# A change to a kernel

A Trainium2 kernel in raw Bass. Each change is traced through the code before it is run; then its result is given, and at the end why.

## The inputs

From the reference program:

~~~python
kernel_name = 'mk_vit_tower_d1_tok_img1024_r4_8304e5'
~~~

The reference program's inputs, by name, type and shape:

~~~text
x: float32 [32, 3, 128, 128]
L0_tok_W: float32 [768, 256]
L0_attn_W_qkv: float32 [256, 3072]
L0_attn_W_out: float32 [1024, 256]
L0_ffn_ln1_g: float32 [256]
L0_ffn_ln1_b: float32 [256]
L0_ffn_ln2_g: float32 [256]
L0_ffn_ln2_b: float32 [256]
L0_ffn_wq: float32 [256, 256]
L0_ffn_bq: float32 [256]
L0_ffn_wk: float32 [256, 256]
L0_ffn_bk: float32 [256]
L0_ffn_wv: float32 [256, 256]
L0_ffn_bv: float32 [256]
L0_ffn_wo: float32 [256, 256]
L0_ffn_bo: float32 [256]
L0_ffn_gate_w: float32 [256, 8]
L0_ffn_gate_b: float32 [8]
L0_ffn_w1: float32 [8, 256, 1024]
L0_ffn_b1: float32 [8, 1024]
L0_ffn_w2: float32 [8, 1024, 256]
L0_ffn_b2: float32 [8, 256]
~~~

## The kernel

This version passes the check below. Parts that the changes do not touch are left out, as marked.

~~~python
from contextlib import ExitStack
import concourse.bass as bass
from concourse import mybir
from concourse.alu_op_type import AluOpType as ALU
F32 = mybir.dt.float32
I32 = mybir.dt.int32
U32 = mybir.dt.uint32
ACT = mybir.ActivationFunctionType
AX_X = mybir.AxisListType.X
P = 128
IMAGES, CHANNELS, IMG, PATCH = 32, 3, 128, 16
GRID = IMG // PATCH
TOKENS = GRID * GRID
HID = 256
KH = HID // P
FEATURES = CHANNELS * PATCH * PATCH
FT = FEATURES // P
GROUP = 4
GROUPS = IMAGES // GROUP
GT = GROUP * TOKENS
FOLD = FEATURES // TOKENS
BANDS = GROUP * CHANNELS * GRID
FEATURE_LOADS = 16 * 2 * GROUP * CHANNELS
TILES = IMAGES * TOKENS // P
HEADS, D1, D2 = 16, 64, 16
PAIRS = HEADS // 2
HD = HEADS * D1
KO = HD // P
EXPERTS, FFN = 8, 1024
KF = FFN // P
SLOT_TILES = TILES + EXPERTS - 1
EPS = 1e-5
KEPT = 2 * HID + 1
NOBODY = 2 * IMAGES * TOKENS
COLUMNS = {"ln1_g": 0, "ln1_b": 2, "ln2_g": 4, "ln2_b": 6, "bq": 8, "bk": 10, "bv": 12, "b1": 14}
ROWS = 14 + EXPERTS * KF
class Part:
    PHASES = {"start": "n", "first": "cn", "body": "cfn", "final": "cf", "last": "f"}
    def __init__(self, kind, i=None):
        self.kind = kind
        self.i = i
        phases = self.PHASES[kind]
        at = {"start": -1, "first": 0, "body": None if i is None else i + 1, "final": GROUPS - 1, "last": GROUPS}[kind]
        self.c = at if "c" in phases else None
        self.f = at - 1 if "f" in phases else None
        self.n = at + 1 if "n" in phases else None
class Ring:
    def __init__(self, nc, ctx, name, uses):
        self.banks = [ctx.enter_context(nc.psum_tensor(f"{name}{b}", [P, 512], F32)) for b in range(2)]
        self.full = [ctx.enter_context(nc.semaphore(f"{name}{b}_full")) for b in range(2)]
        self.emptied = [ctx.enter_context(nc.semaphore(f"{name}{b}_emptied")) for b in range(2)]
        self.uses = {kind: [u for u in uses if u[1] in phases] for kind, phases in Part.PHASES.items()}
        assert all(len(u) % 2 == 0 for u in self.uses.values())
    def _where(self, kind, step):
        return [u[0] for u in self.uses[kind]].index(step)
    def _count(self, kind, b, n=None):
        mine = self.uses[kind][:n][b::2] if n is not None else self.uses[kind][b::2]
        return len(mine), sum(u[2] for u in mine)
    def _before(self, part, b, which):
        start, first, body, final = (self._count(kind, b)[which] for kind in ("start", "first", "body", "final"))
        return {
            "start": 0,
            "first": start,
            "body": start + first + (0 if part.i is None else part.i) * body,
            "final": start + first + (GROUPS - 2) * body,
            "last": start + first + (GROUPS - 2) * body + final,
        }[part.kind]
    def _at(self, part, step, which, inclusive):
        n = self._where(part.kind, step)
        return self._before(part, n % 2, which) + self._count(part.kind, n % 2, n + inclusive)[which]
    def bank(self, part, step):
        return self.banks[self._where(part.kind, step) % 2]
    def wait_empty(self, engine, part, step):
        value = self._at(part, step, 1, 0)
        if not (isinstance(value, int) and value == 0):
            engine.wait_ge(self.emptied[self._where(part.kind, step) % 2], value)
    def wait_full(self, engine, part, step):
        engine.wait_ge(self.full[self._where(part.kind, step) % 2], self._at(part, step, 0, 1))
    def wait_read(self, engine, part, step):
        engine.wait_ge(self.emptied[self._where(part.kind, step) % 2], self._at(part, step, 1, 1))
    def wait_read_in_previous(self, engine, part, step):
        tails = set()
        for kind in {"body": ("first", "body"), "final": ("body",), "last": ("final",)}[part.kind]:
            n = self._where(kind, step)
            tails.add((n % 2, self._count(kind, n % 2)[1] - self._count(kind, n % 2, n + 1)[1]))
        (b, tail), = tails
        engine.wait_ge(self.emptied[b], self._before(part, b, 1) - tail)
    def full_of(self, part, step):
        return self.full[self._where(part.kind, step) % 2]
    def emptied_of(self, part, step):
        return self.emptied[self._where(part.kind, step) % 2]
def vit_tower(nc, x, tok_w, qkv_w, out_w, ln1_g, ln1_b, ln2_g, ln2_b, wq, bq, wk, bk, wv, bv, wo, bo,
              gate_w, gate_b, w1, b1, w2, b2, out):
    ctx = ExitStack()
    with ctx:
        def sb(name, shape, dt=F32, where=ctx):
            return where.enter_context(nc.sbuf_tensor(name, shape, dt))
        def sem(name):
            return ctx.enter_context(nc.semaphore(name))
        slot_rows = nc.dram_tensor("slot_rows", [SLOT_TILES * P, KEPT], F32, kind="Internal").ap()
        kept_all = sb("kept_all", [P, TILES, KEPT])
        logits_all = sb("logits_all", [P, TILES, EXPERTS])
        bo_row = sb("bo_row", [P, HID])
        gate_b_row = sb("gate_b_row", [P, EXPERTS])
        columns = sb("columns", [P, ROWS])
        identity = sb("identity", [P, P])
        earlier = sb("earlier", [P, P])
# ... lines 108 to 118 left out
        def column(name, k, rows=slice(0, P)):
            return columns[rows, COLUMNS[name] + k:COLUMNS[name] + k + 1]
# ... lines 121 to 137 left out
        probsT = sb("probsT", [P, HEADS, P], where=tower)
        h1 = sb("h1", [P, 2, HID], where=tower)
        z = sb("z", [P, 2, HID], where=tower)
        zT = sb("zT", [P, KH, GT], where=tower)
# ... lines 142 to 157 left out
        hnT = sb("hnT", [P, KH, GT], where=tower)
# ... lines 159 to 196 left out
        r_shift = sb("r_shift", [P, EXPERTS], where=experts)
        r_slot = sb("r_slot", [P, TILES], where=experts)
        r_ended = sb("r_ended", [P, SLOT_TILES, EXPERTS - 1], where=experts)
        r_expert = sb("r_expert", [P, SLOT_TILES], where=experts)
        experts.close()
        turn = Ring(nc, ctx, "turn", [
            ("zT0", "c", 1), ("zT1", "c", 1), ("hnT", "f", 1), ("fpT00", "f", 2), ("fpT01", "f", 2),
            ("fpT10", "f", 2), ("fpT11", "f", 2), ("pT00", "c", 2), ("pT01", "c", 2), ("pT10", "c", 2),
            ("pT11", "c", 2), ("z2T", "f", 1)])
        proj = Ring(nc, ctx, "proj", [
            ("qk0", "c", 1), ("qk1", "c", 1), ("qk2", "c", 1), ("qk3", "c", 1), ("fqk0", "f", 1), ("fqk1", "f", 1),
            ("fv0", "f", 1), ("fv1", "f", 1), ("qk4", "c", 1), ("qk5", "c", 1), ("qk6", "c", 1), ("qk7", "c", 1), ("v00", "c", 1),
            ("v01", "c", 1), ("v10", "c", 1), ("v11", "c", 1), ("wo0", "f", 1), ("wo1", "f", 1), ("out0", "c", 1),
            ("gate0", "f", 1), ("gate1", "f", 1), ("tok0", "n", 1), ("tok1", "n", 1), ("out1", "c", 1)])
        score = Ring(nc, ctx, "score", [("fs0", "f", 1), ("fs1", "f", 1), ("fs2", "f", 1), ("fs3", "f", 1),
                                        ("s0", "c", 1), ("s1", "c", 1), ("s2", "c", 1), ("s3", "c", 1)])
        mix = Ring(nc, ctx, "mix", [("fo0", "f", 1), ("fo1", "f", 1), ("o00", "c", 1), ("o01", "c", 1),
                                    ("o10", "c", 1), ("o11", "c", 1)])
        consts_made = sem("consts_made")
        vectors_landed = sem("vectors_landed")
        columns_ready = sem("columns_ready")
        columns_turned = sem("columns_turned")
        rows_landed = sem("rows_landed")
        tok_w_landed = sem("tok_w_landed")
# ... lines 221 to 232 left out
        norm = {n: {s: sem(f"norm_{n}_{s}") for s in ("stats", "moments", "var_eps", "rstd", "out")}
                for n in ("a", "u", "1", "2")}
# ... lines 235 to 266 left out
        def patches_of(n, half):
            at = n * PATCH * PATCH + 1 - half
            return (features[half * TOKENS:(half + 1) * TOKENS, at:at + PATCH * PATCH],
                    patch_rows[n * GRID:(n + 1) * GRID].rearrange("p j r w -> p j (r w)"))
        def of_image(tile, b):
            return tile[:, b // 2, :, b % 2]
        def per_group(per, group, done):
            return group * per + done
        def features_of(group):
            return per_group(FEATURE_LOADS, group, FEATURE_LOADS - FEATURE_LOADS // GROUP)
        block = ctx.enter_context(nc.Block())
        @block.sync
        def _(sync):
            def load_images(g):
                src = x[bass.ds(g * GROUP, GROUP)].rearrange("b c (i r) w -> (b c i) r w", i=GRID)
                sync.dma_start(image_rows[:], src).then_inc(image_landed, 16)
            def load_features(g, channels):
                sync.wait_ge(patch_rows_ready, g + 1)
                for n in channels:
                    for half in range(2):
                        sync.dma_start(*patches_of(n, half)).then_inc(features_landed, 16)
            load_images(0)
            sync.dma_start(tok_w_sb[:], tok_w.rearrange("(t p) h -> p t h", p=P)).then_inc(tok_w_landed, 16)
            for k in range(KH):
                sync.dma_start(qkv_raw[:, k, :], qkv_w[k * P:(k + 1) * P, :]).then_inc(qkv_landed, 16)
            load_features(0, range((GROUP - 1) * CHANNELS))
            sync.dma_start(out_w_sb[:], out_w.rearrange("(c p) h -> p c h", p=P)).then_inc(out_w_landed, 16)
            def next_group(g):
                sync.wait_ge(image_used, g)
                load_images(g)
                load_features(g, range(GROUP * CHANNELS))
            next_group(1)
            sync.wait_ge(empty_row_made, 2)
            sync.dma_start(slot_rows.rearrange("(s p) h -> p s h", p=P),
                           empty_row[:].unsqueeze(1).broadcast_to([P, SLOT_TILES, KEPT])).then_inc(slots_cleared, 16)
            with sync.Fori(2, GROUPS) as g:
                next_group(g)
            def load_expert(e):
                sync.dma_start(expert_w1[:, e], w1[e].rearrange("(k p) f -> p k f", p=P))\
                    .then_inc(expert_landed[e], 16)
                sync.dma_start(expert_w2[:, e], w2[e].rearrange("(c p) h -> p c h", p=P))\
                    .then_inc(expert_landed[e], 16)
            proj.wait_read(sync, Part("final"), "out1")
            for e in range(EXPERTS - 2):
                load_expert(e)
            score.wait_full(sync, Part("last"), "fs3")
            load_expert(EXPERTS - 2)
            for j in range(2):
                proj.wait_read(sync, Part("last"), f"gate{j}")
            sync.wait_ge(normed_kept, TILES)
            def load_slot_tile(s, buffer):
                sync.dma_start(slot_in[:, buffer], slot_rows[bass.ds(s * P, P), :]).then_inc(slot_in_landed[buffer], 16)
            def next_slot_tile(s, buffer):
                sync.wait_ge(slot_inT_full, s + 1)
                sync.wait_ge(slot_based, s + 1)
                load_slot_tile(s + 2, buffer)
            sync.wait_ge(scattered, 16 * TILES)
            load_slot_tile(0, 0)
            sync.dma_start(b2_rows[:], b2.rearrange("e h -> (e h)").partition_broadcast(P)).then_inc(b2_landed, 16)
            load_slot_tile(1, 1)
            load_expert(EXPERTS - 1)
# ... lines 328 to 370 left out
            def root(n, group):
                _, moments, var_eps, rstd = small[n]
                pool.wait_ge(norm[n]["moments"], per_group(2, group, 2))
                pool.tensor_tensor(var_eps[:], moments[:, :, 1], eps[:], ALU.add).then_inc(norm[n]["var_eps"], 1)
                pool.wait_ge(norm[n]["var_eps"], per_group(1, group, 1))
                pool.tensor_tensor(rstd[:], var_eps[:], minus_half[:], ALU.pow).then_inc(norm[n]["rstd"], 1)
            def scale_probs(n, tile, b, group):
                pool.wait_ge(softmax[n]["rsum"], per_group(GROUP, group, b + 1))
                rows = of_image(tile, b)
                pool.tensor_tensor(rows, rows, soft[n][2][:, b].unsqueeze(2).broadcast_to([P, PAIRS, TOKENS]),
                                   ALU.mult).then_inc(softmax[n]["probs"], 1)
            def bo_to_u(part):
                pool.wait_ge(norm["u"]["out"], per_group(2, part.f, 2))
                for j in range(2):
                    pool.tensor_tensor(u_bo[:, j], u[:, j], bo_row[:], ALU.add).then_inc(u_bo_ready, 1)
# ... lines 386 to 397 left out
            def keep_residual(part):
                for j in range(2):
                    proj.wait_read(pool, part, f"wo{j}")
                    pool.tensor_tensor(kept_all[:, bass.ds(part.f * 2 + j, 1), HID:2 * HID], h2[:, j:j + 1], x2[:, j:j + 1],
                                       ALU.add)\
                        .then_inc(residual_kept, 1)
            def keep_normed(part):
                for j in range(2):
                    pool.wait_ge(norm["2"]["out"], per_group(2, part.f, j + 1))
                    pool.tensor_copy(kept_all[:, bass.ds(part.f * 2 + j, 1), 0:HID], z2[:, j:j + 1]).then_inc(normed_kept, 1)
            def work(part):
                c, f, n = part.c, part.f, part.n
                if f is not None:
                    root("u", f)
                    root("1", f)
                    queries_by_head(part, (0, 1, 2))
                    scale_probs("f", fprobs, 0, f)
                    queries_by_head(part, (3,))
                    scale_probs("f", fprobs, 1, f)
                    bo_to_u(part)
                    scale_probs("f", fprobs, 2, f)
                    scale_probs("f", fprobs, 3, f)
                if c is not None:
                    for b in range(GROUP):
                        scale_probs("c", probs, b, c)
                if f is not None:
                    root("2", f)
                    keep_residual(part)
                    keep_normed(part)
                if n is not None:
                    root("a", n)
# ... lines 429 to 457 left out
            def base(s, buffer, pair):
                e = pool.value_load(expert_of[0:1, bass.ds(s, 1)], min_val=0, max_val=EXPERTS - 1)
                pool.wait_ge(slot_in_landed[buffer], (pair + 1) * 16)
                pool.tensor_tensor(slot_base[:, buffer], slot_in[:, buffer, HID:2 * HID], b2_rows[:, bass.ds(e * HID, HID)],
                                   ALU.add)
                pool.tensor_copy(slot_token[:, buffer:buffer + 1], slot_in[:, buffer, 2 * HID:]).then_inc(slot_based, 1)
            def store(s, buffer):
                pool.wait_ge(slot_based, s + 1)
                pool.wait_ge(slot_out_ready, s + 1)
                pool.tensor_tensor(wait_carrier_pool[:, buffer:buffer + 1], eps[:, 0:1], eps[:, 0:1], ALU.add)
                pool.indirect_dma_start(out=out_rows,
                                        out_offset=bass.IndirectOffsetOnAxis(ap=slot_token[:, buffer:buffer + 1], axis=0),
                                        in_=slot_out[:], in_offset=None, bounds_check=IMAGES * TOKENS - 1,
                                        oob_is_err=False).then_inc(slot_out_stored, 16)
# ... lines 472 to 477 left out
            def slot_tile(s, buffer, pair):
                pool.wait_ge(slot_out_stored, 16 * s)
                pool.tensor_tensor(wait_carrier_pool[:, 2 + buffer:3 + buffer], eps[:, 0:1], eps[:, 0:1], ALU.add)
                base(s + 1, 1 - buffer, pair + 1)
                store(s, buffer)
# ... lines 483 to 489 left out
        def _(dve):
            def stats(n, tile, j):
                dve.bn_stats(small[n][0][:, j], tile[:, j]).then_inc(norm[n]["stats"], 1)
            def moments(n, group):
                dve.wait_ge(norm[n]["stats"], per_group(2, group, 2))
                dve.memset(wait_carrier[:], 0.0)
                for j in range(2):
                    dve.bn_aggr(small[n][1][:, j], small[n][0][:, j]).then_inc(norm[n]["moments"], 1)
            def normed(n, dst, src, group):
                dve.wait_ge(norm[n]["rstd"], per_group(1, group, 1))
                for j in range(2):
                    dve.tensor_scalar(dst[:, j], src[:, j], small[n][1][:, j, 0:1], small[n][3][:, j:j + 1],
                                      ALU.subtract, ALU.mult).then_inc(norm[n]["out"], 1)
            def minus_max(n, tile, b, part, step, group):
                score.wait_full(dve, part, step)
                scores = score.bank(part, step)[:].rearrange("p (h t) -> p h t", h=PAIRS)
                dve.tensor_reduce(soft[n][0][:, b], scores, AX_X, ALU.max).then_inc(softmax[n]["max"], 1)
                dve.wait_ge(softmax[n]["max"], per_group(GROUP, group, b + 1))
                dve.tensor_tensor(of_image(tile, b), scores,
                                  soft[n][0][:, b].unsqueeze(2).broadcast_to([P, PAIRS, TOKENS]), ALU.subtract)\
                    .then_inc(score.emptied_of(part, step), 1)
            def row_sums(n, tile, b, group):
                dve.wait_ge(softmax[n]["exp"], per_group(GROUP, group, b + 1))
                dve.tensor_reduce(soft[n][1][:, b], of_image(tile, b), AX_X, ALU.add)\
                    .then_inc(softmax[n]["sum"], 1)
                dve.wait_ge(softmax[n]["sum"], per_group(GROUP, group, b + 1))
                dve.reciprocal(soft[n][2][:, b], soft[n][1][:, b]).then_inc(softmax[n]["rsum"], 1)
            def from_ring(ring, part, step, dst, src):
                ring.wait_full(dve, part, step)
                dve.tensor_copy(dst, src(ring.bank(part, step))).then_inc(ring.emptied_of(part, step), 1)
            def odd_image_blocks(part, steps, dst):
                for g, step in enumerate(steps):
                    turn.wait_full(dve, part, step)
                    src = turn.bank(part, step)[TOKENS:P].rearrange("p (h t) -> p h t", h=8)
                    dve.tensor_copy(dst[TOKENS:P, 8 * g:8 * g + 8, TOKENS:P], src)\
                        .then_inc(turn.emptied_of(part, step), 1)
            def by_patch(g):
                dve.wait_ge(image_landed, 16 * (g + 1))
                dve.tensor_copy(patch_rows[:], image_rows[:].rearrange("p r (j w) -> p j r w", j=GRID))\
                    .then_inc(patch_rows_ready, 1)
            def qk_out(part, m):
                step = f"qk{m}"
                proj.wait_full(dve, part, step)
                bank = proj.bank(part, step)
                dve.tensor_copy(qkT[:, m].rearrange("p s t -> p (s t)"), bank[:]).then_inc(proj.emptied_of(part, step), 1)
            def h2_out(part, j):
                proj.wait_full(dve, part, f"out{j}")
                dve.wait_ge(h1_moved, per_group(1, part.c, 1))
                dve.tensor_tensor(h2[:, j], proj.bank(part, f"out{j}")[:, 0:HID], h2[:, j], ALU.add)\
                    .then_inc(proj.emptied_of(part, f"out{j}"), 1)
            def work(part):
                c, f, n = part.c, part.f, part.n
                if f is not None:
                    proj.wait_read_in_previous(dve, part, "out1")
                    for j in range(2):
                        stats("u", h2, j)
                    moments("u", f)
                    normed("u", u, h2, f)
                    dve.wait_ge(norm["u"]["out"], per_group(2, f, 2))
                    for j in range(2):
                        stats("1", u, j)
# ... lines 551 to 559 left out
                if f is not None:
# ... lines 561 to 563 left out
                    dve.tensor_scalar(fkT[:, 1], bank[:, GT:2 * GT], column("bk", 1), None, ALU.add)\
                        .then_inc(proj.emptied_of(part, "fqk1"), 1)
                    minus_max("f", fprobs, 0, part, "fs0", f)
                if c is not None:
# ... lines 568 to 599 left out
                if f is not None:
                    mix.wait_full(dve, part, "fo1")
                    for k in range(KH):
                        ins = dve.tensor_scalar(foT[:, 1, k], mix.bank(part, "fo1")[:, k * P:(k + 1) * P], column("bv", k),
                                                None, ALU.add)
                    ins.then_inc(mix.emptied_of(part, "fo1"), 1)
                if c is not None:
                    row_sums("c", probs, 3, c)
                    odd_image_blocks(part, ("pT00", "pT01"), probsT)
                if f is not None:
                    for j in range(2):
                        dve.wait_ge(u_bo_ready, per_group(2, f, j + 1))
                        proj.wait_full(dve, part, f"wo{j}")
                        dve.tensor_tensor(x2[:, j], proj.bank(part, f"wo{j}")[:, 0:HID], u_bo[:, j], ALU.add)\
                            .then_inc(proj.emptied_of(part, f"wo{j}"), 1)
                    for j in range(2):
                        proj.wait_read(dve, part, f"wo{j}")
                        stats("2", x2, j)
                    moments("2", f)
                if c is not None:
                    from_ring(mix, part, "o01", oT[:, 0, KO // 2:], lambda bank: bank[:].rearrange("p (a t) -> p a t", t=P))
                    odd_image_blocks(part, ("pT10", "pT11"), probsT)
                if f is not None:
                    normed("2", z2, x2, f)
                if c is not None:
                    from_ring(mix, part, "o11", oT[:, 1, KO // 2:], lambda bank: bank[:].rearrange("p (a t) -> p a t", t=P))
                    h2_out(part, 0)
                if f is not None:
                    for j in range(2):
                        proj.wait_full(dve, part, f"gate{j}")
                        dve.tensor_tensor(logits_all[:, bass.ds(f * 2 + j, 1)],
                                          proj.bank(part, f"gate{j}")[:, 0:EXPERTS].unsqueeze(1),
                                          gate_b_row[:].unsqueeze(1), ALU.add)\
                            .then_inc(proj.emptied_of(part, f"gate{j}"), 1)
                if n is not None:
                    if c is not None:
                        dve.wait_ge(h1_moved, per_group(1, c, 1))
                    from_ring(proj, part, "tok1", h1[:, 1], lambda bank: bank[:, 0:HID])
                    for j in range(2):
                        proj.wait_read(dve, part, f"tok{j}")
                        stats("a", h1, j)
                    moments("a", n)
                    normed("a", z, h1, n)
                if c is not None:
                    h2_out(part, 1)
            by_patch(0)
            dve.wait_ge(qkv_landed, 32)
            by_kind = qkv_raw[:].rearrange("p k (m c s) -> p k s m c", m=PAIRS, s=3)
            for s in range(2):
                dve.tensor_copy(qk_w[:, 0, :, s], by_kind[:, 0, s])
            dve.tensor_copy(v_w[:, 0].rearrange("p (m c) -> p m c", m=PAIRS), by_kind[:, 0, 2]).then_inc(qkv_sorted, 1)
            work(Part("start"))
# ... lines 652 to 662 left out
            def then(ins):
                steps[0] += 1
                ins.then_inc(route, 1)
                dve.wait_ge(route, steps[0])
            last = Part("last")
            for j in range(2):
                proj.wait_read(dve, last, f"gate{j}")
            dve.wait_ge(normed_kept, TILES)
            by_tile = [P, TILES, EXPERTS]
            ranks_of = iota_expert[:].unsqueeze(1).broadcast_to(by_tile)
            then(dve.tensor_reduce(r_max[:], logits_all[:], AX_X, ALU.max))
            then(dve.tensor_tensor(r_cand[:], logits_all[:], r_max[:].unsqueeze(2).broadcast_to(by_tile), ALU.is_lt))
            then(dve.scalar_tensor_tensor(r_cand[:], r_cand[:], float(EXPERTS), ranks_of, ALU.mult, ALU.add))
# ... lines 676 to 704 left out
            def expert(s):
                return dve.value_load(expert_of[0:1, bass.ds(s, 1)], min_val=0, max_val=EXPERTS - 1)
            def rows_in(s):
                turn_bank = turn.banks[0]
                dve.wait_ge(slot_inT_full, s + 1)
                for k in range(KH):
                    ins = dve.tensor_scalar(slot_inT[:, k], turn_bank[:, k * P:(k + 1) * P], column("ln2_g", k),
                                            column("ln2_b", k), ALU.mult, ALU.add)
                ins.then_inc(slot_inT_ready, 1)
            def mid_half(s):
                dve.wait_ge(mid_full[1], s + 1)
                dve.tensor_copy(mid[:, 512:], proj.banks[1][:]).then_inc(mid_ready[1], 1)
            def biases(s):
                dve.tensor_copy(b1_now[:], columns[:, bass.ds(expert(s) * KF + COLUMNS["b1"], KF)]).then_inc(b1_ready, 1)
            def midT_half(s):
                dve.wait_ge(midT_full[1], s + 1)
                dve.wait_ge(b1_ready, s + 1)
                for n in range(KF // 2):
                    c = KF // 2 + n
                    ins = dve.tensor_scalar(midT[:, c], score.banks[1][:, n * P:(n + 1) * P], b1_now[:, c:c + 1], 0.0,
                                            ALU.add, ALU.max)
                ins.then_inc(midT_ready[1], 1)
            def rows_out(s, buffer, first=False):
                dve.wait_ge(slot_out_full, s + 1)
                dve.wait_ge(slot_based, s + 1)
                if not first:
                    dve.wait_ge(slot_out_stored, s * 16)
                dve.tensor_tensor(slot_out[:], mix.banks[0][:, 0:HID], slot_base[:, buffer], ALU.add)\
                    .then_inc(slot_out_ready, 1)
            def slot_tile(s, buffer, first=False, more=True):
                midT_half(s)
                dve.wait_ge(midT_ready[0], s + 1)
                dve.wait_ge(midT_ready[1], s + 1)
                biases(s + 1)
                mid_half(s + 1)
                if more:
                    rows_in(s + 2)
                rows_out(s, buffer, first)
# ... lines 743 to 754 left out
        def _(act):
            def from_ring(ring, part, step, dst, src):
                ring.wait_full(act, part, step)
                act.activation(dst, src(ring.bank(part, step)), ACT.Copy).then_inc(ring.emptied_of(part, step), 1)
            def exps(n, tile, b, part, step, scale):
                score.wait_read(act, part, step)
                act.activation(of_image(tile, b), of_image(tile, b), ACT.Exp, scale=scale).then_inc(softmax[n]["exp"], 1)
            def even_image_blocks(part, steps, dst):
                for g, step in enumerate(steps):
                    turn.wait_full(act, part, step)
                    src = turn.bank(part, step)[0:TOKENS].rearrange("p (h t) -> p h t", h=8)
                    act.activation(dst[0:TOKENS, 8 * g:8 * g + 8, 0:TOKENS], src, ACT.Copy)\
                        .then_inc(turn.emptied_of(part, step), 1)
            def qk_out(part, m):
                step = f"qk{m}"
                proj.wait_full(act, part, step)
                bank = proj.bank(part, step)
                act.activation(qkT[:, m].rearrange("p s t -> p (s t)"), bank[:], ACT.Copy)\
                    .then_inc(proj.emptied_of(part, step), 1)
            def work(part):
                c, f, n = part.c, part.f, part.n
                if c is not None:
                    for j in range(2):
                        from_ring(turn, part, f"zT{j}", zT[:, :, j * P:(j + 1) * P],
                                  lambda bank: bank[:, 0:HID].rearrange("p (k t) -> p k t", k=KH))
                    qk_out(part, 0)
                    qk_out(part, 2)
                if f is not None:
                    turn.wait_full(act, part, "hnT")
                    for k in range(KH):
                        ins = act.activation(hnT[:, k], turn.bank(part, "hnT")[:, k * GT:(k + 1) * GT], ACT.Identity,
                                             scale=column("ln1_g", k), bias=column("ln1_b", k))
                    ins.then_inc(turn.emptied_of(part, "hnT"), 1)
                    proj.wait_full(act, part, "fqk0")
                    bank = proj.bank(part, "fqk0")
                    act.activation(fq[:, 0], bank[:, 0:GT], ACT.Identity, bias=column("bq", 0))
                    act.activation(fkT[:, 0], bank[:, GT:2 * GT], ACT.Identity, bias=column("bk", 0))\
                        .then_inc(proj.emptied_of(part, "fqk0"), 1)
                    for j in range(2):
                        proj.wait_full(act, part, f"fv{j}")
                        by_pair = proj.bank(part, f"fv{j}")[:, 0:HID].rearrange("p (g s d) -> p g s d", s=2, d=D2)
                        pairs = fv_heads[:, j].rearrange("p (g s) (r d) -> p g s r d", s=2, d=D2)
                        for side in range(2):
                            ins = act.activation(pairs[:, :, side, side], by_pair[:, :, side], ACT.Copy)
                        ins.then_inc(proj.emptied_of(part, f"fv{j}"), 1)
                if c is not None:
                    qk_out(part, 4)
# ... lines 802 to 833 left out
                if f is not None:
                    turn.wait_full(act, part, "z2T")
                    for k in range(KH):
                        ins = act.activation(hn2T[:, k], turn.bank(part, "z2T")[:, k * GT:(k + 1) * GT], ACT.Identity,
                                             scale=column("ln2_g", k), bias=column("ln2_b", k))
                    ins.then_inc(turn.emptied_of(part, "z2T"), 1)
                if c is not None:
                    if f is not None:
                        act.wait_ge(residual_kept, per_group(2, f, 2))
                    act.activation(h2[:], h1[:], ACT.Copy).then_inc(h1_moved, 1)
                    from_ring(mix, part, "o10", oT[:, 1, 0:KO // 2], lambda bank: bank[:].rearrange("p (a t) -> p a t", t=P))
                if n is not None:
                    if c is not None:
                        act.wait_ge(h1_moved, per_group(1, c, 1))
                    from_ring(proj, part, "tok0", h1[:, 0], lambda bank: bank[:, 0:HID])
            act.wait_ge(qkv_landed, 32)
            by_kind = qkv_raw[:].rearrange("p k (m c s) -> p k s m c", m=PAIRS, s=3)
            act.activation(qk_w[:, 1, :, 0], by_kind[:, 1, 0], ACT.Copy)
            act.activation(qk_w[:, 1, :, 1], by_kind[:, 1, 1], ACT.Copy).then_inc(qkv_sorted, 1)
            work(Part("start"))
            act.wait_ge(blocks_zero, 1)
            work(Part("first"))
# ... lines 856 to 861 left out
            def mid_half(s):
                act.wait_ge(mid_full[0], s + 1)
                act.activation(mid[:, 0:512], proj.banks[0][:], ACT.Copy).then_inc(mid_ready[0], 1)
            def midT_half(s):
                act.wait_ge(midT_full[0], s + 1)
                act.wait_ge(b1_ready, s + 1)
                for c in range(KF // 2):
                    ins = act.activation(midT[:, c], score.banks[0][:, c * P:(c + 1) * P], ACT.Relu, bias=b1_now[:, c:c + 1])
                ins.then_inc(midT_ready[0], 1)
# ... lines 871 to 876 left out
        def _(pe):
            def group_of(out_ap, pairs):
                for n, (lhsT, rhs) in enumerate(pairs):
                    ins = pe.matmul(out_ap, lhsT, rhs, start=(n == 0), stop=(n == len(pairs) - 1))
                return ins
            def carry_wait(bank):
                pe.matmul(bank[0:32, 0:2], identity[:, 0:32], identity[:, 0:2], start=True, stop=True)
            def tokens(part):
                if part.kind == "start":
                    pe.wait_ge(last_image_landed, FEATURE_LOADS // GROUP)
                pe.wait_ge(features_landed, features_of(part.n))
                for j in range(2):
                    proj.wait_empty(pe, part, f"tok{j}")
                    group_of(proj.bank(part, f"tok{j}")[:, 0:HID],
                             [(by_token[:, j * P:(j + 1) * P, 2 * t], tok_w_sb[:, t]) for t in range(FT)])\
                        .then_inc(proj.full_of(part, f"tok{j}"), 1)
            def turn_rows(part, step, rows, ready, count):
                turn.wait_empty(pe, part, step)
                for j in range(2):
                    pe.wait_ge(ready, per_group(2, count, j + 1))
                    for k in range(KH):
                        ins = pe.transpose(turn.bank(part, step)[:, k * GT + j * P:k * GT + (j + 1) * P],
                                           rows[:, j, k * P:(k + 1) * P], identity[:])
                ins.then_inc(turn.full_of(part, step), 1)
            def turn_z(part):
                for j in range(2):
                    pe.wait_ge(norm["a"]["out"], per_group(2, part.c, j + 1))
                    turn.wait_empty(pe, part, f"zT{j}")
                    for k in range(KH):
                        ins = pe.transpose(turn.bank(part, f"zT{j}")[:, k * P:(k + 1) * P], z[:, j, k * P:(k + 1) * P],
                                           identity[:])
                        if (j, k) == (0, 0):
                            ins.then_inc(image_used, 1)
                    ins.then_inc(turn.full_of(part, f"zT{j}"), 1)
            def qk(part, m):
                step = f"qk{m}"
                if m == 0:
                    for j in range(2):
                        turn.wait_read(pe, part, f"zT{j}")
                proj.wait_empty(pe, part, step)
                for s in range(2):
                    ins = group_of(proj.bank(part, step)[:, s * GT:(s + 1) * GT],
                                   [(qk_w[:, k, m, s], zT[:, k]) for k in range(KH)])
                ins.then_inc(proj.full_of(part, step), 1)
            def values(part, j):
                for half in range(2):
                    step = f"v{j}{half}"
                    proj.wait_empty(pe, part, step)
                    for k in range(KH):
                        ins = pe.matmul(proj.bank(part, step)[:], zT[:, k, j * P:(j + 1) * P],
                                        v_w[:, k, half * 512:(half + 1) * 512], start=(k == 0), stop=(k == KH - 1))
                    ins.then_inc(proj.full_of(part, step), 1)
            def scores(part, b):
                if b == 0:
# ... lines 931 to 935 left out
                for m in range(PAIRS):
                    for rows in (slice(0, D1), slice(D1, 2 * D1)):
                        ins = pe.matmul(score.bank(part, step)[rows, m * TOKENS:(m + 1) * TOKENS],
                                        qkT[rows, m, 0, b * TOKENS:(b + 1) * TOKENS],
                                        qkT[rows, m, 1, b * TOKENS:(b + 1) * TOKENS], start=True, stop=True)
                ins.then_inc(score.full_of(part, step), 1)
            def fscores(part, b):
                pe.wait_ge(fq_heads_ready, per_group(GROUP * KH, part.f, KH * (b + 1)))
                step = f"fs{b}"
                score.wait_empty(pe, part, step)
                for m in range(KH):
                    for g in range(PAIRS // KH):
                        at = (m * PAIRS // KH + g) * TOKENS
                        ins = pe.matmul(score.bank(part, step)[:, at:at + TOKENS],
                                        fq_heads[:, b % 2, m, 2 * g:2 * g + 2].rearrange("p h t -> p (h t)"),
                                        fkT[:, m, b * TOKENS:(b + 1) * TOKENS], start=True, stop=True)
                ins.then_inc(score.full_of(part, step), 1)
            def turn_probs(part, n, tile, j, group):
                pe.wait_ge(softmax[n]["probs"], per_group(GROUP, group, 2 * j + 2))
                for g in range(2):
                    step = f"{'f' if n == 'f' else ''}pT{j}{g}"
                    turn.wait_empty(pe, part, step)
                    for q in range(4):
                        m = 4 * g + q
                        ins = pe.transpose(turn.bank(part, step)[:, q * P:(q + 1) * P],
                                           tile[:, j, m].rearrange("p b t -> p (b t)"), identity[:])
                    ins.then_inc(turn.full_of(part, step), 1)
            def mix_values(part, j):
                for g in range(2):
                    turn.wait_read(pe, part, f"pT{j}{g}")
                    proj.wait_read(pe, part, f"v{j}{g}")
                for g in range(2):
                    step = f"o{j}{g}"
                    mix.wait_empty(pe, part, step)
                    for n in range(8):
                        h = 8 * g + n
                        rows = slice(h % 2 * D1, (h % 2 + 1) * D1)
                        ins = pe.matmul(mix.bank(part, step)[rows, n // 2 * P:(n // 2 + 1) * P],
                                        v_sb[:, j, h * D1:(h + 1) * D1], probsT[:, h], start=True, stop=True)
                    ins.then_inc(mix.full_of(part, step), 1)
# ... lines 976 to 987 left out
            def fout(part, j):
                mix.wait_read(pe, part, f"fo{j}")
                proj.wait_empty(pe, part, f"wo{j}")
                group_of(proj.bank(part, f"wo{j}")[:, 0:HID], [(foT[:, j, k], wo_sb[:, k]) for k in range(KH)])\
                    .then_inc(proj.full_of(part, f"wo{j}"), 1)
            def out_proj(part, j):
                for g in range(2):
                    mix.wait_read(pe, part, f"o{j}{g}")
                proj.wait_empty(pe, part, f"out{j}")
                group_of(proj.bank(part, f"out{j}")[:, 0:HID], [(oT[:, j, k], out_w_sb[:, k]) for k in range(KO)])\
                    .then_inc(proj.full_of(part, f"out{j}"), 1)
            def fqkv(part):
                turn.wait_read(pe, part, "hnT")
                for m in range(KH):
                    proj.wait_empty(pe, part, f"fqk{m}")
                    for s, weights in enumerate((wq_sb, wk_sb)):
                        ins = group_of(proj.bank(part, f"fqk{m}")[:, s * GT:(s + 1) * GT],
                                       [(weights[:, k, m * P:(m + 1) * P], hnT[:, k]) for k in range(KH)])
                    ins.then_inc(proj.full_of(part, f"fqk{m}"), 1)
                for j in range(2):
                    proj.wait_empty(pe, part, f"fv{j}")
                    group_of(proj.bank(part, f"fv{j}")[:, 0:HID],
                             [(hnT[:, k, j * P:(j + 1) * P], wv_sb[:, k]) for k in range(KH)])\
                        .then_inc(proj.full_of(part, f"fv{j}"), 1)
            def gate(part):
                turn.wait_read(pe, part, "z2T")
                for j in range(2):
                    proj.wait_empty(pe, part, f"gate{j}")
                    group_of(proj.bank(part, f"gate{j}")[:, 0:EXPERTS],
                             [(hn2T[:, k, j * P:(j + 1) * P], gate_w_sb[:, k]) for k in range(KH)])\
                        .then_inc(proj.full_of(part, f"gate{j}"), 1)
            def work(part):
                c, f, n = part.c, part.f, part.n
                if c is not None:
                    turn_z(part)
                    for m in range(3):
                        qk(part, m)
                if f is not None:
                    turn_rows(part, "hnT", z1, norm["1"]["out"], f)
                if c is not None:
                    qk(part, 3)
# ... lines 1029 to 1075 left out
                        pe.wait_ge(out_w_landed, 16)
                    out_proj(part, 0)
                if f is not None:
                    turn_rows(part, "z2T", z2, norm["2"]["out"], f)
                if c is not None:
                    mix_values(part, 1)
                if f is not None:
                    gate(part)
                if n is not None:
                    tokens(part)
                if c is not None:
                    out_proj(part, 1)
            pe.wait_ge(consts_made, 3)
            pe.wait_ge(tok_w_landed, 16)
            work(Part("start"))
            pe.wait_ge(qkv_sorted, 3)
            first = Part("first")
            work(first)
            for g in range(2):
                turn.wait_read(pe, first, f"pT1{g}")
            pe.wait_ge(vectors_landed, 128)
            pe.transpose(turn.banks[0][:, 0:ROWS], vector_rows[:], identity[0:ROWS, 0:ROWS]).then_inc(columns_turned, 1)
            pe.wait_ge(columns_ready, 1)
            pe.wait_ge(small_w_landed, 80)
            with pe.Fori(0, GROUPS - 2) as i:
                work(Part("body", i))
# ... lines 1102 to 1108 left out
            def expert(s):
                return pe.value_load(expert_of[0:1, bass.ds(s, 1)], min_val=0, max_val=EXPERTS - 1)
            def turn_in(s, buffer, pair):
                pe.wait_ge(slot_in_landed[buffer], (pair + 1) * 16)
                for k in range(KH):
                    ins = pe.transpose(turn.banks[0][:, k * P:(k + 1) * P], slot_in[:, buffer, k * P:(k + 1) * P],
                                       identity[:])
                ins.then_inc(slot_inT_full, 1)
            def up(s, e):
                pe.wait_ge(experts_resident, e + 1)
                pe.wait_ge(slot_inT_ready, s + 1)
                for half in range(2):
                    group_of(proj.banks[half][:],
                             [(slot_inT[:, k], expert_w[:, bass.ds(e, 1), k * FFN + half * 512:k * FFN + (half + 1) * 512])
                              for k in range(KH)]).then_inc(mid_full[half], 1)
            def turn_mid(s):
                for half in range(2):
                    pe.wait_ge(mid_ready[half], s + 1)
                    for n in range(KF // 2):
                        at = (half * KF // 2 + n) * P
                        ins = pe.transpose(score.banks[half][:, n * P:(n + 1) * P], mid[:, at:at + P], identity[:])
                    ins.then_inc(midT_full[half], 1)
            def down(s, e):
                for half in range(2):
                    pe.wait_ge(midT_ready[half], s + 1)
                group_of(mix.banks[0][:, 0:HID],
                         [(midT[:, c], expert_w[:, bass.ds(e, 1), KH * FFN + c * HID:KH * FFN + (c + 1) * HID])
                          for c in range(KF)]).then_inc(slot_out_full, 1)
# ... lines 1137 to 1139 left out
            def slot_tile(s, buffer, pair):
                turn_mid(s)
                up(s + 1, expert(s + 1))
                turn_in(s + 2, buffer, pair + 1)
                down(s, expert(s))
# ... lines 1145 to 1153 left out
_INS = ["x", "L0_tok_W", "L0_attn_W_qkv", "L0_attn_W_out", "L0_ffn_ln1_g", "L0_ffn_ln1_b", "L0_ffn_ln2_g",
        "L0_ffn_ln2_b", "L0_ffn_wq", "L0_ffn_bq", "L0_ffn_wk", "L0_ffn_bk", "L0_ffn_wv", "L0_ffn_bv", "L0_ffn_wo",
        "L0_ffn_bo", "L0_ffn_gate_w", "L0_ffn_gate_b", "L0_ffn_w1", "L0_ffn_b1", "L0_ffn_w2", "L0_ffn_b2"]
def kernel(**inputs):
# ... lines 1158 to 1162 left out
    for name in _INS:
        a = np.ascontiguousarray(inputs[name])
        arrays[f"in_{name}"] = a
        args.append(nc.dram_tensor(f"in_{name}", a.shape, mybir.dt.from_np(a.dtype), kind="ExternalInput").ap())
    args.append(nc.dram_tensor("tower_out", (IMAGES, TOKENS, HID), F32, kind="ExternalOutput").ap())
# ... lines 1168 to 1171 left out
~~~

## The check

Each version is built for the chip and then run in the instruction-level simulator with its race detector on. The run must end, and the outputs must be finite and agree with the reference within bounds. A version can fail by a data race, a semaphore race, a deadlock, NaN or inf, wrong values, a read of memory that it has not written, or a refusal by the build. The simulator fills memory that was never written with NaN and refuses most reads of bytes that still belong to an earlier tile.

## Change 1, to the kernel above

~~~diff
--- before.py
+++ after.py
@@ -80,7 +80,7 @@
         engine.wait_ge(self.emptied[self._where(part.kind, step) % 2], self._at(part, step, 1, 1))
     def wait_read_in_previous(self, engine, part, step):
         tails = set()
-        for kind in {"body": ("first", "body"), "final": ("body",), "last": ("final",)}[part.kind]:
+        for kind in {"first": ("start",), "body": ("first", "body"), "final": ("body",), "last": ("final",)}[part.kind]:
             n = self._where(kind, step)
             tails.add((n % 2, self._count(kind, n % 2)[1] - self._count(kind, n % 2, n + 1)[1]))
         (b, tail), = tails
@@ -200,18 +200,18 @@
         r_expert = sb("r_expert", [P, SLOT_TILES], where=experts)
         experts.close()
         turn = Ring(nc, ctx, "turn", [
-            ("zT0", "c", 1), ("zT1", "c", 1), ("hnT", "f", 1), ("fpT00", "f", 2), ("fpT01", "f", 2),
+            ("hnT", "f", 1), ("fpT00", "f", 2), ("fpT01", "f", 2),
             ("fpT10", "f", 2), ("fpT11", "f", 2), ("pT00", "c", 2), ("pT01", "c", 2), ("pT10", "c", 2),
-            ("pT11", "c", 2), ("z2T", "f", 1)])
+            ("pT11", "c", 2), ("z2T", "f", 1), ("zT0", "n", 1), ("zT1", "n", 1)])
         proj = Ring(nc, ctx, "proj", [
             ("qk0", "c", 1), ("qk1", "c", 1), ("qk2", "c", 1), ("qk3", "c", 1), ("fqk0", "f", 1), ("fqk1", "f", 1),
             ("fv0", "f", 1), ("fv1", "f", 1), ("qk4", "c", 1), ("qk5", "c", 1), ("qk6", "c", 1), ("qk7", "c", 1), ("v00", "c", 1),
             ("v01", "c", 1), ("v10", "c", 1), ("v11", "c", 1), ("wo0", "f", 1), ("wo1", "f", 1), ("out0", "c", 1),
-            ("gate0", "f", 1), ("gate1", "f", 1), ("tok0", "n", 1), ("tok1", "n", 1), ("out1", "c", 1)])
+            ("tok0", "n", 1), ("tok1", "n", 1), ("out1", "c", 1)])
         score = Ring(nc, ctx, "score", [("fs0", "f", 1), ("fs1", "f", 1), ("fs2", "f", 1), ("fs3", "f", 1),
                                         ("s0", "c", 1), ("s1", "c", 1), ("s2", "c", 1), ("s3", "c", 1)])
         mix = Ring(nc, ctx, "mix", [("fo0", "f", 1), ("fo1", "f", 1), ("o00", "c", 1), ("o01", "c", 1),
-                                    ("o10", "c", 1), ("o11", "c", 1)])
+                                    ("o10", "c", 1), ("o11", "c", 1), ("gate0", "f", 1), ("gate1", "f", 1)])
         consts_made = sem("consts_made")
         vectors_landed = sem("vectors_landed")
         columns_ready = sem("columns_ready")
@@ -312,7 +312,7 @@
             score.wait_full(sync, Part("last"), "fs3")
             load_expert(EXPERTS - 2)
             for j in range(2):
-                proj.wait_read(sync, Part("last"), f"gate{j}")
+                mix.wait_read(sync, Part("last"), f"gate{j}")
             sync.wait_ge(normed_kept, TILES)
             def load_slot_tile(s, buffer):
                 sync.dma_start(slot_in[:, buffer], slot_rows[bass.ds(s * P, P), :]).then_inc(slot_in_landed[buffer], 16)
@@ -537,6 +537,13 @@
                 dve.wait_ge(h1_moved, per_group(1, part.c, 1))
                 dve.tensor_tensor(h2[:, j], proj.bank(part, f"out{j}")[:, 0:HID], h2[:, j], ALU.add)\
                     .then_inc(proj.emptied_of(part, f"out{j}"), 1)
+            def logits_out(part):
+                for j in range(2):
+                    mix.wait_full(dve, part, f"gate{j}")
+                    dve.tensor_tensor(logits_all[:, bass.ds(part.f * 2 + j, 1)],
+                                      mix.bank(part, f"gate{j}")[:, 0:EXPERTS].unsqueeze(1),
+                                      gate_b_row[:].unsqueeze(1), ALU.add)\
+                        .then_inc(mix.emptied_of(part, f"gate{j}"), 1)
             def work(part):
                 c, f, n = part.c, part.f, part.n
                 if f is not None:
@@ -604,8 +611,8 @@
                                                 None, ALU.add)
                     ins.then_inc(mix.emptied_of(part, "fo1"), 1)
                 if c is not None:
+                    odd_image_blocks(part, ("pT00", "pT01"), probsT)
                     row_sums("c", probs, 3, c)
-                    odd_image_blocks(part, ("pT00", "pT01"), probsT)
                 if f is not None:
                     for j in range(2):
                         dve.wait_ge(u_bo_ready, per_group(2, f, j + 1))
@@ -622,15 +629,8 @@
                 if f is not None:
                     normed("2", z2, x2, f)
                 if c is not None:
+                    h2_out(part, 0)
                     from_ring(mix, part, "o11", oT[:, 1, KO // 2:], lambda bank: bank[:].rearrange("p (a t) -> p a t", t=P))
-                    h2_out(part, 0)
-                if f is not None:
-                    for j in range(2):
-                        proj.wait_full(dve, part, f"gate{j}")
-                        dve.tensor_tensor(logits_all[:, bass.ds(f * 2 + j, 1)],
-                                          proj.bank(part, f"gate{j}")[:, 0:EXPERTS].unsqueeze(1),
-                                          gate_b_row[:].unsqueeze(1), ALU.add)\
-                            .then_inc(proj.emptied_of(part, f"gate{j}"), 1)
                 if n is not None:
                     if c is not None:
                         dve.wait_ge(h1_moved, per_group(1, c, 1))
@@ -642,6 +642,8 @@
                     normed("a", z, h1, n)
                 if c is not None:
                     h2_out(part, 1)
+                if f is not None:
+                    logits_out(part)
             by_patch(0)
             dve.wait_ge(qkv_landed, 32)
             by_kind = qkv_raw[:].rearrange("p k (m c s) -> p k s m c", m=PAIRS, s=3)
@@ -666,7 +668,7 @@
                 dve.wait_ge(route, steps[0])
             last = Part("last")
             for j in range(2):
-                proj.wait_read(dve, last, f"gate{j}")
+                mix.wait_read(dve, last, f"gate{j}")
             dve.wait_ge(normed_kept, TILES)
             by_tile = [P, TILES, EXPERTS]
             ranks_of = iota_expert[:].unsqueeze(1).broadcast_to(by_tile)
@@ -774,9 +776,6 @@
             def work(part):
                 c, f, n = part.c, part.f, part.n
                 if c is not None:
-                    for j in range(2):
-                        from_ring(turn, part, f"zT{j}", zT[:, :, j * P:(j + 1) * P],
-                                  lambda bank: bank[:, 0:HID].rearrange("p (k t) -> p k t", k=KH))
                     qk_out(part, 0)
                     qk_out(part, 2)
                 if f is not None:
@@ -846,6 +845,9 @@
                     if c is not None:
                         act.wait_ge(h1_moved, per_group(1, c, 1))
                     from_ring(proj, part, "tok0", h1[:, 0], lambda bank: bank[:, 0:HID])
+                    for j in range(2):
+                        from_ring(turn, part, f"zT{j}", zT[:, :, j * P:(j + 1) * P],
+                                  lambda bank: bank[:, 0:HID].rearrange("p (k t) -> p k t", k=KH))
             act.wait_ge(qkv_landed, 32)
             by_kind = qkv_raw[:].rearrange("p k (m c s) -> p k s m c", m=PAIRS, s=3)
             act.activation(qk_w[:, 1, :, 0], by_kind[:, 1, 0], ACT.Copy)
@@ -900,7 +902,7 @@
                 ins.then_inc(turn.full_of(part, step), 1)
             def turn_z(part):
                 for j in range(2):
-                    pe.wait_ge(norm["a"]["out"], per_group(2, part.c, j + 1))
+                    pe.wait_ge(norm["a"]["out"], per_group(2, part.n, j + 1))
                     turn.wait_empty(pe, part, f"zT{j}")
                     for k in range(KH):
                         ins = pe.transpose(turn.bank(part, f"zT{j}")[:, k * P:(k + 1) * P], z[:, j, k * P:(k + 1) * P],
@@ -912,7 +914,7 @@
                 step = f"qk{m}"
                 if m == 0:
                     for j in range(2):
-                        turn.wait_read(pe, part, f"zT{j}")
+                        turn.wait_read_in_previous(pe, part, f"zT{j}")
                 proj.wait_empty(pe, part, step)
                 for s in range(2):
                     ins = group_of(proj.bank(part, step)[:, s * GT:(s + 1) * GT],
@@ -1012,14 +1014,13 @@
             def gate(part):
                 turn.wait_read(pe, part, "z2T")
                 for j in range(2):
-                    proj.wait_empty(pe, part, f"gate{j}")
-                    group_of(proj.bank(part, f"gate{j}")[:, 0:EXPERTS],
+                    mix.wait_empty(pe, part, f"gate{j}")
+                    group_of(mix.bank(part, f"gate{j}")[:, 0:EXPERTS],
                              [(hn2T[:, k, j * P:(j + 1) * P], gate_w_sb[:, k]) for k in range(KH)])\
-                        .then_inc(proj.full_of(part, f"gate{j}"), 1)
+                        .then_inc(mix.full_of(part, f"gate{j}"), 1)
             def work(part):
                 c, f, n = part.c, part.f, part.n
                 if c is not None:
-                    turn_z(part)
                     for m in range(3):
                         qk(part, m)
                 if f is not None:
@@ -1079,12 +1080,14 @@
                     turn_rows(part, "z2T", z2, norm["2"]["out"], f)
                 if c is not None:
                     mix_values(part, 1)
-                if f is not None:
-                    gate(part)
                 if n is not None:
                     tokens(part)
                 if c is not None:
                     out_proj(part, 1)
+                if n is not None:
+                    turn_z(part)
+                if f is not None:
+                    gate(part)
             pe.wait_ge(consts_made, 3)
             pe.wait_ge(tok_w_landed, 16)
             work(Part("start"))
~~~

### Trace

1. Hunks in order.
- `wait_read_in_previous` gains "first": ("start",).
- `turn`: zT0/zT1 move from phase "c" at the front to "n" at the end. `proj` loses gate0/gate1. `mix` gains them at its end.
- sync and the DVE routing prologue wait on `mix` for the gate reads.
- DVE gets `logits_out` on `mix`, called at the end of `work`; `odd_image_blocks` goes before `row_sums("c", probs, 3, c)`; `h2_out(part, 0)` goes before the o11 copy.
- ACT copies zT at the end of a part with `n`, after tok0.
- PE: `turn_z` counts by `part.n` and comes after `out_proj(part, 1)`; `qk` waits through `wait_read_in_previous`; `gate` writes `mix` and is last.

2. Ring parities.
- turn start: zT0 on bank 0, zT1 on bank 1.
- turn first: pT00, pT01, pT10, pT11, zT0, zT1, which is 6 uses. pT00, pT10 and zT0 are on bank 0.
- turn body: 12 uses, with zT0 at index 10 (bank 0) and zT1 at index 11 (bank 1). Final has 10 uses, last has 6.
- proj: start 2, first 16, body 22, final 20, last 6.
- mix: first 4, body 8, final 8, last 4.
All are even, so the assert holds.

3. Does `qk` wait on the right value? For "first", zT0 has tail 0 and the value before is 1 on bank 0; start's single ACT increment meets it. For body i=0, bank 0 holds start 1 plus first 2+2+1 = 5, so 6. A middle trip adds i times the body count. In "body" the tails from first and body are both 0 on one bank, so `(b, tail), = tails` unpacks. Final takes body's zT0, also tail 0. out1 has index 15 in first, 21 in body and 19 in final: always bank 1 with tail 0. These waits are sound.

4. Can ACT overwrite zT while PE still reads it for group c? `turn_z` is issued after `values` and `qk` on PE. The Trainium skill (TensorE page) states that matmuls start and complete in program order, so `full` of zT0 implies that those reads are finished. For z, DVE writes it after tok1 is full, which PE signals after the previous part's `turn_z`. For h1, ACT's next `h2` copy follows its wait for zT1 full, which PE raises after both norm "a" outputs. No hazard is found here.

5. `image_used`: start's `turn_z` (n=0) raises it to 1 and sync's `next_group(1)` waits for 1. First raises it to 2 for `next_group(2)`. The sequence is the earlier one, with the call issued at the end of the previous part.

6. Deadlock? In body, tok0 is proj index 19 on bank 1, after wo1. tok1 is index 20 on bank 0, after out0, which `h2_out(part, 0)` empties before DVE reaches tok1. That needs `h1_moved`, which ACT gives before its o10 copy and tok0. out1 on bank 1 needs tok0 read. `turn_z` needs pool's `root("a", n)` and DVE's `normed`, neither of which needs `gate`. `gate` needs mix bank 0 emptied by ACT's o10 copy and bank 1 emptied by DVE's o11 copy, both of which DVE and ACT reach without `gate`. DVE's `h2_out(part, 1)` precedes `logits_out`, and PE's `out_proj(part, 1)` precedes `gate`, so the orders agree. The pT00 copy ahead of `row_sums` for b=3 needs only probs 0 and 1, scaled earlier. No cycle appears in the printed lines; parts of `scores` and `work` are left out.

7. Do early expert loads hit live data? sync waits for final's out1 read. Final's `gate` may still be running, but hn2T and gate_w_sb are also needed in last, so they must already be spared by those loads. The exact aliasing is left out.

8. Expert phase and mix bank 0: `down` follows `slot_in_landed`, which sync issues only after `mix.wait_read(sync, Part("last"), ...)` for both gates. That closes the new gate bank. wo0/wo1 were read before z2, hence before the gates.

9. Other direct users of turn banks: after `work(first)` PE runs:
`for g in range(2): turn.wait_read(pe, first, f"pT1{g}")`
`pe.wait_ge(vectors_landed, 128)`
`pe.transpose(turn.banks[0][:, 0:ROWS], vector_rows[:], identity[0:ROWS, 0:ROWS])`.
The diff does not touch these. Do they still cover the last use of bank 0? Formerly first's order was zT0, zT1, pT00, pT01, pT10, pT11, so pT10 was the last on bank 0. Now zT0 follows it at index 4, on bank 0.

10. Values at that point: bank 0 `emptied` is 1 from start, plus 2 for pT00 and 2 for pT10. `wait_read(first, "pT10")` asks for 5. ACT's zT0 copy would bring it to 6, and nothing asks for 6 before the transpose. `vectors_landed` counts DMAs only. The zT1 fill waits for pT11 on bank 1 and for norm "a" output 2, neither of which follows ACT's read. In "first", `gate` is skipped because f is None.

11. Both sides: ACT runs `from_ring(turn, part, "zT0", ...)`, reading `bank[:, 0:HID]`, columns 0 to 255 of turn bank 0 on all partitions. PE writes columns 0 to 77 (ROWS = 14 + 64) of the same bank. ACT waits only for zT0's `full`. The later body `qk` wait for 6 comes after the transpose and cannot protect it. The write is therefore unordered with the read: it can replace zT for group 1, and the Trainium skill (PSUM page) makes a TensorE write beside a ScalarE read of one bank and quadrant a collision.

12. Ranking: the missing order is in straight-line code met once on every run, before the body loop, and no earlier fault was found. Corrupted values would be only a consequence of one interleaving, while the detector looks at ordering. The forecast is a data race on turn bank 0 between ACT's zT0 copy in "first" and PE's transpose of `vector_rows`.

Verdict before the run: it fails with a data race (chance of passing: 4 in 100).

### Result

The version failed with a data race.

~~~text
PsumBankConflict: PSUM bank conflict (core 0): Activation READ(turn0) and the earlier PE WRITE(turn0) both use PSUM bank 0, partitions 0-31, and nothing orders them: the earlier instruction is PE instruction #205 and engine Activation is only synchronized with PE instructions through #202.
Prior Instruction I-2167 :  PE Matmult wait:S[vectors_landed]>=128 out=[dt.float32@turn0_set:[[512, 128], [1, 78]]] in=[dt.float32@identity_set:[[128, 78], [1, 78]], dt.float32@vector_rows_set:[[128, 78], [1, 128]]] start_tensor_calc=True stop_tensor_calc=True is_transpose=True tile_size=(128, 128) tile_position=(0, 0)  update:S[columns_turned]++1
Current Instruction I-1637 : ACT Activation wait:S[turn0_full]>=4 out=[dt.float32@zT_set:[[512, 128], [256, 2], [1, 128]]] in=[dt.float32@turn0_set:[[512, 128], [1, 256]], 0, 1, 0] func=ActivationFunctionType.Copy  update:S[turn0_emptied]++1
~~~

## Trying a fix

Steps 9 to 11 found it: PE #205 is the 78-column `vector_rows` transpose, and the Activation read with `turn0_full` >= 4 is the zT0 copy in "first". The wait must ask bank 0 for 6, not 5, so `zT{g}` replaces `pT1{g}`.

~~~diff
--- before.py
+++ after.py
@@ -1096,5 +1096,5 @@
             work(first)
             for g in range(2):
-                turn.wait_read(pe, first, f"pT1{g}")
+                turn.wait_read(pe, first, f"zT{g}")
             pe.wait_ge(vectors_landed, 128)
             pe.transpose(turn.banks[0][:, 0:ROWS], vector_rows[:], identity[0:ROWS, 0:ROWS]).then_inc(columns_turned, 1)
~~~

In "first" each bank's `emptied` now has to reach 6: one from start, four from the probability blocks, one from the zT copy. That orders the transpose after every earlier reader. ACT makes both copies without needing `columns_ready`, so no cycle should follow. The printed expert-phase bank uses stay covered by the gate waits. The remaining risk is a fault hidden by this early stop, in the body loop or in left-out lines. Chance of passing: 83 in 100.

The patched version passed the check.

The run shows that waiting for both `zT` copies removes the reported conflict, and no further fault showed; the patched version was not run on a chip. The patch cures the fault with real order and keeps the whole change. PE now waits there for both of ACT's `zT` copies, which `qk` 0 of the first body trip asks for in any case. The bank 1 half, `zT1`, goes beyond the reported pair and was not tested alone.

## Why change 1 failed

The rule is that a write to a PSUM bank must be ordered after every earlier read of that bank by another engine on the same partitions. The race detector enforces it, and the PSUM page of the Trainium skill says that colliding readers mostly get wrong data. A chip could also put transposed vectors into `zT` if the write lands first; not run.

In the passing kernel `zT0` came first on its bank, so the wait for `pT10` already covered its copy.

The trace in hindsight. The forecast was right, and by the real cause. Steps 9 to 11 decided it, and the message confirms the pair. The doubts about parities, the `qk` waits, deadlock and the moved gates are settled as far as the simulator goes, since the patched version passed. Step 7 rested on aliasing in left-out lines and on an inference; step 6 covered only printed lines.

To carry over. When a step is moved within a ring's order, check each one-off user of that ring's banks outside the ring: it must be ordered, by its own wait or by another, after the reads of the step that is now last before it on the bank.
